# Expert W1/W3 weight transposes moved to a new list of steps, with the waits on the PSUM bank they share adapted

A Trainium2 kernel in raw Bass, reviewed for correctness before it was run.

## The reference

~~~python
import numpy as np
import jax
import jax.numpy as jnp
def _softmax(x, axis=-1):
    return jax.nn.softmax(x, axis=axis)
def _gelu(x):
    return jax.nn.gelu(x, approximate=True)
def _silu(x):
    return jax.nn.silu(x)
def _sigmoid(x):
    return jax.nn.sigmoid(x)
def _layernorm(x, axis=-1, eps=1e-05):
    m = jnp.mean(x, axis=axis, keepdims=True)
    v = jnp.var(x, axis=axis, keepdims=True)
    return (x - m) / jnp.sqrt(v + eps)
def _scatter_add(tgt, idx, src, axis=0):
    return tgt.at[idx].add(src)
def _segment_sum(src, seg, n):
    return jax.ops.segment_sum(src, seg, n)
kernel_name = 'mk_prb_d1_jaxref_r8_77c25b'
def setup_inputs(seed: int=0):
    np.random.seed(seed)
    _w = jnp.asarray
    def _L0_attn_setup():
        import math
        import jax, jax.numpy as jnp
        import numpy as np
        B, L, D, H, DK = (4, 128, 128, 16, 64)
        key = jax.random.key(seed)
        ks = jax.random.split(key, 9)
        s = 0.02
        return {'source': jax.random.normal(ks[0], (B, L, D), dtype=jnp.float32), 'Wq': jax.random.normal(ks[1], (H, D, DK), dtype=jnp.float32) * s, 'bq': jax.random.normal(ks[2], (H, DK), dtype=jnp.float32) * s, 'Wk': jax.random.normal(ks[3], (H, D, DK), dtype=jnp.float32) * s, 'bk': jax.random.normal(ks[4], (H, DK), dtype=jnp.float32) * s, 'Wv': jax.random.normal(ks[5], (H, D, DK), dtype=jnp.float32) * s, 'bv': jax.random.normal(ks[6], (H, DK), dtype=jnp.float32) * s, 'Wc': jax.random.normal(ks[7], (H * DK, D), dtype=jnp.float32) * s, 'bc': jax.random.normal(ks[8], (D,), dtype=jnp.float32) * s}
    _L0_attn_in = _L0_attn_setup()
    def _L0_ffn_setup():
        import jax, jax.numpy as jnp
        import numpy as np
        E = 8
        TOP_K = 2
        ROUTE_SCALE = 1.0
        ALPHA = 1.702
        LIMIT = 7.0
        D = 128
        F = 128
        B, S = (2, 128)
        def swiglu(h):
            g = jnp.minimum(h[..., ::2], LIMIT)
            l = jnp.clip(h[..., 1::2], -LIMIT, LIMIT)
            return g * jax.nn.sigmoid(ALPHA * g) * (l + 1.0)
        if __name__ == '__main__':
            out = reference(**setup_inputs())
            print(out.shape, out.dtype)
        key = jax.random.key(seed)
        ks = jax.random.split(key, 16)
        sd = 1.0 / np.sqrt(D)
        sf = 1.0 / np.sqrt(F)
        return {'x': jax.random.normal(ks[0], (B, S, D), jnp.float32), 'gate_w': jax.random.normal(ks[1], (E, D), jnp.float32) * sd, 'gate_b': jax.random.normal(ks[2], (E,), jnp.float32) * 0.01, 'w1': jax.random.normal(ks[3], (E, 2 * F, D), jnp.float32) * sd, 'b1': jax.random.normal(ks[4], (E, 2 * F), jnp.float32) * 0.01, 'w3': jax.random.normal(ks[5], (E, 2 * F, D), jnp.float32) * sd, 'b3': jax.random.normal(ks[6], (E, 2 * F), jnp.float32) * 0.01, 'w2': jax.random.normal(ks[7], (E, D, F), jnp.float32) * sf, 'b2': jax.random.normal(ks[8], (E, D), jnp.float32) * 0.01, 'sw1': jax.random.normal(ks[9], (2 * F, D), jnp.float32) * sd, 'sb1': jax.random.normal(ks[10], (2 * F,), jnp.float32) * 0.01, 'sw3': jax.random.normal(ks[11], (2 * F, D), jnp.float32) * sd, 'sb3': jax.random.normal(ks[12], (2 * F,), jnp.float32) * 0.01, 'sw2': jax.random.normal(ks[13], (D, F), jnp.float32) * sf, 'sb2': jax.random.normal(ks[14], (D,), jnp.float32) * 0.01}
    _L0_ffn_in = _L0_ffn_setup()
    _d = {'L0_attn_source': _L0_attn_in['source'], 'L0_attn_Wq': _L0_attn_in['Wq'], 'L0_attn_bq': _L0_attn_in['bq'], 'L0_attn_Wk': _L0_attn_in['Wk'], 'L0_attn_bk': _L0_attn_in['bk'], 'L0_attn_Wv': _L0_attn_in['Wv'], 'L0_attn_bv': _L0_attn_in['bv'], 'L0_attn_Wc': _L0_attn_in['Wc'], 'L0_attn_bc': _L0_attn_in['bc'], 'L0_ffn_gate_w': _L0_ffn_in['gate_w'], 'L0_ffn_gate_b': _L0_ffn_in['gate_b'], 'L0_ffn_w1': _L0_ffn_in['w1'], 'L0_ffn_b1': _L0_ffn_in['b1'], 'L0_ffn_w3': _L0_ffn_in['w3'], 'L0_ffn_b3': _L0_ffn_in['b3'], 'L0_ffn_w2': _L0_ffn_in['w2'], 'L0_ffn_b2': _L0_ffn_in['b2'], 'L0_ffn_sw1': _L0_ffn_in['sw1'], 'L0_ffn_sb1': _L0_ffn_in['sb1'], 'L0_ffn_sw3': _L0_ffn_in['sw3'], 'L0_ffn_sb3': _L0_ffn_in['sb3'], 'L0_ffn_sw2': _L0_ffn_in['sw2'], 'L0_ffn_sb2': _L0_ffn_in['sb2']}
    _x0 = _d['L0_attn_source']
    _d['L0_attn_source'] = jax.random.normal(jax.random.fold_in(jax.random.key(seed), 1), (32, 256, 128), dtype=_x0.dtype)
    del _x0
    return _d
def reference(L0_attn_source, L0_attn_Wq, L0_attn_bq, L0_attn_Wk, L0_attn_bk, L0_attn_Wv, L0_attn_bv, L0_attn_Wc, L0_attn_bc, L0_ffn_gate_w, L0_ffn_gate_b, L0_ffn_w1, L0_ffn_b1, L0_ffn_w3, L0_ffn_b3, L0_ffn_w2, L0_ffn_b2, L0_ffn_sw1, L0_ffn_sb1, L0_ffn_sw3, L0_ffn_sb3, L0_ffn_sw2, L0_ffn_sb2):
    def _L0_attn_ref(source, Wq, bq, Wk, bk, Wv, bv, Wc, bc):
        import math
        import jax, jax.numpy as jnp
        import numpy as np
        B, L, D, H, DK = (4, 128, 128, 16, 64)
        Ln = source.shape[1]
        dk = Wq.shape[-1]
        q = jnp.einsum('bld,hdk->bhlk', source, Wq) + bq[None, :, None, :]
        k = jnp.einsum('bld,hdk->bhlk', source, Wk) + bk[None, :, None, :]
        v = jnp.einsum('bld,hdk->bhlk', source, Wv) + bv[None, :, None, :]
        scores = jnp.einsum('bhqd,bhkd->bhqk', q, k) / math.sqrt(dk)
        mask = jnp.triu(jnp.full((Ln, Ln), -jnp.inf, dtype=scores.dtype), k=1)
        attn = jax.nn.softmax(scores + mask, axis=2)
        out = jnp.einsum('bhqk,bhkd->bhqd', attn, v)
        heads = out.transpose(0, 2, 1, 3).reshape(out.shape[0], Ln, -1)
        return heads @ Wc + bc
    def _L0_ffn_ref(x, gate_w, gate_b, w1, b1, w3, b3, w2, b2, sw1, sb1, sw3, sb3, sw2, sb2):
        import jax, jax.numpy as jnp
        import numpy as np
        E = 8
        TOP_K = 2
        ROUTE_SCALE = 1.0
        ALPHA = 1.702
        LIMIT = 7.0
        D = 128
        F = 128
        B, S = (2, 128)
        def swiglu(h):
            g = jnp.minimum(h[..., ::2], LIMIT)
            l = jnp.clip(h[..., 1::2], -LIMIT, LIMIT)
            return g * jax.nn.sigmoid(ALPHA * g) * (l + 1.0)
        if __name__ == '__main__':
            out = reference(**setup_inputs())
            print(out.shape, out.dtype)
        inp_shape = x.shape
        xt = x.reshape(-1, D)
        logits = xt @ gate_w.T
        scores = jax.nn.softmax(logits.astype(jnp.float32), axis=-1)
        biased = scores + gate_b.astype(jnp.float32)
        idx = jax.lax.top_k(biased, TOP_K)[1]
        weights = (jnp.take_along_axis(scores, idx, axis=-1) * ROUTE_SCALE).astype(x.dtype)
        cw = jnp.sum(jax.nn.one_hot(idx, E, dtype=x.dtype) * weights[..., None], axis=1)
        h1 = jnp.einsum('td,efd->etf', xt, w1) + b1[:, None, :]
        h3 = jnp.einsum('td,efd->etf', xt, w3) + b3[:, None, :]
        a = swiglu(h1 * h3)
        y = jnp.einsum('etf,edf->etd', a, w2) + b2[:, None, :]
        routed = jnp.einsum('te,etd->td', cw, y)
        sh = swiglu((xt @ sw1.T + sb1) * (xt @ sw3.T + sb3))
        shared = sh @ sw2.T + sb2
        return (routed + shared).reshape(inp_shape)
    x = L0_attn_source
    xn = _layernorm(x, axis=-1)
    x = x + _L0_attn_ref(xn, L0_attn_Wq, L0_attn_bq, L0_attn_Wk, L0_attn_bk, L0_attn_Wv, L0_attn_bv, L0_attn_Wc, L0_attn_bc) + _L0_ffn_ref(xn, L0_ffn_gate_w, L0_ffn_gate_b, L0_ffn_w1, L0_ffn_b1, L0_ffn_w3, L0_ffn_b3, L0_ffn_w2, L0_ffn_b2, L0_ffn_sw1, L0_ffn_sb1, L0_ffn_sw3, L0_ffn_sb3, L0_ffn_sw2, L0_ffn_sb2)
    return x
_drawn_inputs = setup_inputs
def setup_inputs(seed=0):
    import zlib
    import numpy as np
    out = dict(_drawn_inputs(seed))
    spreads = {}
    factors = {'L0_attn_Wq': 8.0,
     'L0_attn_bq': 64.0,
     'L0_attn_Wk': 8.0,
     'L0_attn_bk': 8.0,
     'L0_attn_Wv': 3.716,
     'L0_attn_bv': 4.507,
     'L0_attn_Wc': 2.904,
     'L0_attn_bc': 3.936,
     'L0_ffn_b1': 8.0,
     'L0_ffn_b3': 8.0,
     'L0_ffn_b2': 23.99,
     'L0_ffn_sb1': 6.761,
     'L0_ffn_sb3': 7.356,
     'L0_ffn_sb2': 8.0}
    for name, (base, spread) in spreads.items():
        noise = np.random.default_rng([zlib.crc32(name.encode()), seed]).standard_normal(out[name].shape)
        drawn = base * np.exp(spread * noise) if base else spread * noise
        out[name] = jnp.asarray(drawn.astype(out[name].dtype))
    for name, factor in factors.items():
        out[name] = (out[name] * factor).astype(out[name].dtype)
    return out
~~~

## The kernel before

This version passed the check below.

Parts that the change does not touch are left out, as marked.

~~~python
from contextlib import ExitStack
import numpy as np
import concourse.bass as bass
from concourse import mybir
ALU = mybir.AluOpType
ACT = mybir.ActivationFunctionType
AX = mybir.AxisListType
F32 = mybir.dt.float32
F32R = mybir.dt.float32r
I32 = mybir.dt.int32
U32 = mybir.dt.uint32
P = 128
H, DK = 16, 64
PAIRS = H // 2
STEPS = PAIRS
E = 8
NE = E + 1
LIMIT = 7.0
ALPHA = 1.702
EPS = 1e-5
MASKED = -1e30
GROUP = 4
XS = 3
HALVES = 2
FIRST_R, END_R = 6, 30
R_PER_SEQ = STEPS - 2
def is_int(v):
    return isinstance(v, int)
def units_before(b):
    if is_int(b) and b <= FIRST_R:
        return 2 * b
    if is_int(b) and b > END_R:
        return 2 * FIRST_R + STEPS * (END_R - FIRST_R) + 2 * (b - END_R)
    return STEPS * b - (STEPS - 2) * FIRST_R
def adds_before(b):
    if is_int(b):
# ... lines 37 to 44 left out
def add_index_of_seq(b):
    late = 3 if not is_int(b) or FIRST_R <= b < END_R else 0
    return adds_before(b + 1) + late
def add_index_of_tile(b, j):
    if j >= 3:
        return adds_before(b + 1) + j - 3
    late = 0 if is_int(b) and b == FIRST_R else 3
    return adds_before(b) + late + 1 + j
class Unit:
    def __init__(self, b, s, end):
        if s < 0:
            b, s = b - 1, s + STEPS
        routing = not is_int(b) or FIRST_R <= b < END_R
        there = not is_int(b) or 0 <= b < end
        self.shared = there and s < 2
        self.routed = there and s >= 2 and routing
        self.there = self.shared or self.routed
        self.tt, self.j, self.b = s, s - 2, b
        self.q = s % 2
        if self.there:
# ... lines 65 to 67 left out
def build(nc, source, Wq, bq, Wk, bk, Wv, bv, Wc, bc, gate_w, gate_b, w1, b1, w3, b3, w2, b2,
          sw1, sb1, sw3, sb3, sw2, sb2, out):
    B, L, D = source.shape
    assert D == P and L == 2 * P
    KT = L // P
    TILES = B * KT
    TOKENS = TILES * P
    GROUPS = TILES // GROUP
    HT = TILES // HALVES
    RT = 2 * HT + E
    assert RT * HALVES == R_PER_SEQ * (END_R - FIRST_R)
    SCALE = float(DK) ** -0.5
    QCOLS = [L - P * kt for kt in range(KT)]
    QOFF = [sum(QCOLS[:kt]) for kt in range(KT)]
    SW = sum(QCOLS)
    HALF_SEQS = B // HALVES
    SCATTERS = 4
    SCATTERS_LATE = 9
    SCATTER_STEPS = -(-2 * HT // SCATTERS)
    STATS_FIRST = 3
    STATS_PARTS = [slice(0, 2 * GROUP * STATS_FIRST), slice(2 * GROUP * STATS_FIRST, TILES)]
    SMALL, CONSTS = 7, 7
    RT_CHOSEN, RT_COUNTED, RT_STEPS = 25, 37, 52
    x_rows = source.rearrange("b l d -> (b l) d")
    out_rows = out.rearrange("b l d -> (b l) d")
    xnT_dram = nc.dram_tensor("xnT_dram", (B, P, 2 * L), F32).ap()
    xn_dram = nc.dram_tensor("xn_dram", (TOKENS + P, P), F32).ap()
    sum_dram = nc.dram_tensor("sum_dram", (TOKENS + P, P), F32).ap()
    slots_dram = [nc.dram_tensor(f"slots_dram{h}", (P * RT, 2), I32).ap() for h in range(HALVES)]
    ctx = ExitStack()
    with ctx:
        def sb(name, shape, dt=F32):
            return ctx.enter_context(nc.sbuf_tensor(name, shape, dt))
        def ps(name):
            return ctx.enter_context(nc.psum_tensor(name, [P, 512], F32))
        def sem(name):
            return ctx.enter_context(nc.semaphore(name))
# ... lines 105 to 111 left out
        wqkv = [sb(f"wqkv{part}", [P, 3, H * DK], F32R) for part in range(2)]
        w13 = [sb(f"w13{part}", [P, NE * 4 * P], F32R) for part in range(2)]
        w2T = sb("w2T", [P, NE * P])
        wc = sb("wc", [P, PAIRS, P])
        gateT = [sb(f"gateT{part}", [P, E], F32R) for part in range(2)]
        b13 = sb("b13", [P, NE * 4 * P], F32R)
        b2r = sb("b2r", [P, NE * P], F32R)
        bv_bb = sb("bv_bb", [P, H * DK])
        bqk = sb("bqk", [P, 2, PAIRS])
# ... lines 121 to 123 left out
        raw_first = sb("raw_first", [P, 2, P])
        bias_rows = [[sb(f"bias13_{k}", [2 * NE, 2 * P], F32R if k else F32),
                      sb(f"bias2_{k}", [NE, P], F32R if k else F32)] for k in range(3)]
        xs = sb("xs", [P, XS, 2 * GROUP, P])
        stats = sb("stats", [P, XS, 2 * GROUP, 6])
# ... lines 129 to 196 left out
        gate_hi = sem("gate_hi")
        w2T_ready = sem("w2T_ready")
        wT_hi = sem("wT_hi")
        wT_lo = sem("wT_lo")
        qkv_hi = sem("qkv_hi")
        weights_ready = sem("weights_ready")
# ... lines 203 to 221 left out
        counted = sem("counted")
        scattered = [sem(f"scattered{h}") for h in range(HALVES)]
        slots_in = [sem(f"slots_in{h}") for h in range(HALVES)]
        first_xT = sem("first_xT")
        xT_in = [sem(f"xT_in{i}") for i in range(2)]
        qk_proj = sem("qk_proj")
        qk_ready = sem("qk_ready")
        scores_done = sem("scores_done")
        masked = sem("masked")
        probs_ready = sem("probs_ready")
        rdenom_done = sem("rdenom_done")
        v_proj = sem("v_proj")
        v_biased = sem("v_biased")
        v_scaled = sem("v_scaled")
        av_done = sem("av_done")
        heads_ready = sem("heads_ready")
        wc_done = sem("wc_done")
        y_ready = sem("y_ready")
        added = sem("added")
        slot_ready = sem("slot_ready")
        xu_in = [sem(f"xu_in{i}") for i in range(2)]
        xuT_done = sem("xuT_done")
        xuT_hi = sem("xuT_hi")
        xuT_lo = sem("xuT_lo")
        h_done = sem("h_done")
        h1_copied = sem("h1_copied")
        hgl_done = sem("hgl_done")
        g_ready = sem("g_ready")
        l_ready = sem("l_ready")
        tanh_done = sem("tanh_done")
        tg_done = sem("tg_done")
        a_ready = sem("a_ready")
        aT_done = sem("aT_done")
        aT_ready = sem("aT_ready")
        yu_done = sem("yu_done")
        yu_ready = sem("yu_ready")
        out_stored = sem("out_stored")
        waits_apart = sem("waits_apart")
        def apart(eng):
            eng.sem_inc(waits_apart, 1)
        def unit(b, s):
            return Unit(b, s, B)
        def group_at(b, s, late):
            if not is_int(b):
                return None
            k = STEPS * b + s - late
            g = k // 2 + 1
            return g if k >= 0 and k % 2 == 0 and g < GROUPS else None
        def half_at(b, s, late):
            if not is_int(b):
                return None
            for h in range(HALVES):
                if STEPS * b + s == 2 * (GROUPS // HALVES * (h + 1) - 2) + 3 + late:
                    return h
            return None
        def w13_raw(e):
            return raw[:, 3 if e == E else 2 + e % 2, 0:4 * P].rearrange("p (w u d) -> p w u d", w=2, u=2)
        w2_raw = raw[:, 0, :].rearrange("p (e f) -> p e f", e=E)
        sw2_raw, gate_raw = raw_first[:, 0, :], raw_first[0:E, 1, :]
        def stats_at(b, s):
            k = STEPS * b + s if is_int(b) else 0
            return STATS_FIRST + k // 2 if k % 2 and k // 2 < GROUPS // 2 - STATS_FIRST else None
        def w13_at(b, s):
            return 4 * b + s - 3 if is_int(b) and b < E // 4 and 3 <= s < 7 else None
        def w2_at(b, s):
            return b if is_int(b) and b < E // 4 and s == 2 else None
        weight_of_slot = slot[:, :, 1:2].bitcast(F32)
        block = ctx.enter_context(nc.Block())
        def main_loop(eng, sequence):
            for i in range(FIRST_R // 2 + 1):
                for par in range(2):
                    sequence(i, par)
            with eng.Fori(FIRST_R // 2 + 1, END_R // 2) as i:
                for par in range(2):
                    sequence(i, par)
            for i in range(END_R // 2, B // 2):
                for par in range(2):
                    sequence(i, par)
        @block.sync
        def _(sp):
            raw13, raw2 = bias_rows[0]
            for w, (routed, shared) in enumerate(((b1, sb1), (b3, sb3))):
                sp.dma_start(raw13[w * NE:w * NE + E, :], routed).then_inc(bias_raw_in, 16)
                sp.dma_start(raw13[w * NE + E:w * NE + NE, :], shared.rearrange("(a f) -> a f", a=1)).then_inc(bias_raw_in, 16)
            sp.dma_start(raw2[0:E, :], b2).then_inc(bias_raw_in, 16)
            sp.dma_start(raw2[E:NE, :], sb2.rearrange("(a f) -> a f", a=1)).then_inc(bias_raw_in, 16)
            for i, w in enumerate((Wq, Wk, Wv)):
                sp.dma_start(raw[:, i, :].rearrange("p (h k) -> p h k", h=H), w.rearrange("h d k -> d h k")).then_inc(raw_qkv_in, 16)
            def load_w13(e):
                for w, (routed, shared) in enumerate(((w1, sw1), (w3, sw3))):
                    src = routed[e] if e < E else shared
                    sp.dma_start(w13_raw(e)[:, w], src.rearrange("(u p) d -> p u d", p=P)).then_inc(raw_13_in[1 if e == E else e % 2], 16)
            load_w13(E)
            sp.dma_start(sw2_raw, sw2).then_inc(first_raw_in, 16)
            sp.dma_start(gate_raw, gate_w).then_inc(first_raw_in, 16)
            sp.dma_start(wc[:, :, :], Wc.rearrange("(c p) n -> p c n", p=P)).then_inc(small_in, 16)
            for j, bias in enumerate((bq, bk)):
                sp.dma_start(bqk[:, j, :], bias.rearrange("(c u) k -> (u k) c", u=2), allow_slow_non_contiguous=True).then_inc(small_in, 16)
            sp.dma_start(gate_bb[:, :], gate_b.rearrange("(a e) -> a e", a=1).to_broadcast([P, E])).then_inc(small_in, 16)
            for k, bias in enumerate((bc, sb2)):
                sp.dma_start(out_bias[:, k, :], bias.rearrange("(a e) -> a e", a=1).to_broadcast([P, P])).then_inc(small_in, 16)
            sp.dma_start(bv_bb[:, :], bv.rearrange("h k -> (h k)").rearrange("(a n) -> a n", a=1).to_broadcast([P, H * DK])).then_inc(small_in, 16)
            def load_x(g):
                sp.dma_start(xg[:, g % 2], x_rows[g * GROUP * P:(g + 1) * GROUP * P].rearrange("(t p) d -> p t d", p=P)).then_inc(xg_in[g % 2], 16)
            load_x(0)
            load_x(1)
            sp.wait_ge(zeroed, 2)
            sp.wait_ge(bias_hi, 2)
            sp.wait_ge(bias_lo, 2)
            for part, row in enumerate((0, 32)):
                p13, p2 = bias_rows[1 + part]
                for w in range(2):
                    sp.dma_start(b13[row:row + 1, :].bitcast(F32).rearrange("p (e w f) -> p e w f", e=NE, w=2)[:, :, w, :],
                                 p13[w * NE:(w + 1) * NE, :].bitcast(F32)).then_inc(bias_in, 16)
                sp.dma_start(b2r[row:row + 1, :].bitcast(F32).rearrange("p (e d) -> p e d", e=NE), p2[:, :].bitcast(F32)).then_inc(bias_in, 16)
            sp.wait_ge(zeroed_dve, 1)
            sp.dma_start(xn_dram[TOKENS:TOKENS + P, :], zeros[:, :]).then_inc(sum_init, 16)
            sp.dma_start(sum_dram[TOKENS:TOKENS + P, :], zeros[:, :]).then_inc(sum_init, 16)
            def store_xn(g):
                sp.wait_ge(xn_done, g + 1)
                sp.dma_start(xn_dram[g * GROUP * P:(g + 1) * GROUP * P].rearrange("(t p) d -> p t d", p=P), xg[:, g % 2]).then_inc(xn_stored[g % 2], 16)
            def store_xnT(g):
                sp.wait_ge(xnT_lo, g + 1)
                for part in range(2):
                    n = GROUP // KT
                    dst = xnT_dram[g * n:(g + 1) * n].rearrange("s p (a l) -> p s a l", a=2)[:, :, part]
# ... lines 348 to 369 left out
            for b in range(FIRST_R):
                for s in range(STEPS):
                    g = group_at(b, s, 0)
                    if g is not None:
# ... lines 374 to 379 left out
                    if g is not None:
                        store_xnT(g)
                    if STEPS * b + s in (6, 8, 10, 12):
                        init_sum((STEPS * b + s - 6) // 2)
                    e = w13_at(b, s)
                    if e is not None and e + 2 < E:
                        sp.wait_ge(wT_done, e + 2)
# ... lines 387 to 415 left out
        def _(pool):
# ... lines 417 to 437 left out
            def scatter_slots(h, part, first):
# ... lines 439 to 442 left out
                n0 = (part - late) * SCATTERS + late * SCATTERS // 2
                n1 = n0 + (SCATTERS // 2 if part >= first else SCATTERS)
                for n in range(n0, min(n1, 2 * HT)):
                    c, t = divmod(n, HT)
                    pool.indirect_dma_start(
# ... lines 448 to 464 left out
            def before_add(n):
                if is_int(n) and n == 0:
                    pool.wait_ge(sum_init, 16 * 6)
                else:
                    pool.wait_ge(added, 16 * n)
                    apart(pool)
# ... lines 471 to 482 left out
            def sequence(i, par):
                b = 2 * i + par
                for s in range(STEPS):
                    nxt = unit(b, s + 2)
                    if s + 2 < STEPS and nxt.routed:
                        gather(nxt)
                    u = unit(b, s - 3)
# ... lines 490 to 493 left out
                    for part in range(2 * SCATTER_STEPS):
                        h = half_at(b, s, SCATTERS_LATE + part)
                        if h is not None:
                            scatter_slots(h, part, STEPS * (FIRST_R - b) - s + part)
            main_loop(pool, sequence)
            add_seq(B - 1, 1)
        @block.scalar
        def _(act):
# ... lines 502 to 505 left out
            def split_w13(e, bank):
                act.wait_ge(wT_done, 1 if e == E else e + 2)
                for w in range(2):
                    ins = act.activation(w13[0][:, (4 * e + 2 * w) * P:(4 * e + 2 * w + 2) * P].rearrange("p (two j) -> p two j", two=2),
                                         bank[:, 2 * P * w:2 * P * (w + 1)].rearrange("p (j two) -> p two j", two=2), ACT.Copy)
                ins.then_inc(wT_hi, 1)
            def halve_w2(e, n, bank, k):
                act.wait_ge(w2T_done, k)
                act.activation(w2T[:, e * P:(e + n) * P], bank[:, 0:n * P], ACT.Copy, scale=0.5).then_inc(w2T_ready, 1)
            def take_root(part):
                act.wait_ge(moments_done, part + 1)
# ... lines 517 to 568 left out
            def weigh(u):
                act.wait_ge(yu_done, u.r + 1)
                if not is_int(u.r) or u.r >= 2:
                    b, j = (u.b, u.j - 2) if u.j >= 2 else (u.b - 1, u.j + R_PER_SEQ - 2)
                    act.wait_ge(added, 16 * (add_index_of_tile(b, j) + 1))
                act.activation(yu[:, u.q, :], p_t[:, 2 * P:3 * P], ACT.Copy, scale=weight_of_slot[:, u.j, :]).then_inc(yu_ready, 1)
            def sequence(i, par):
                b = 2 * i + par
                for s in range(STEPS):
                    if s + 1 < PAIRS:
                        qk_evac(b, s + 1)
# ... lines 580 to 582 left out
                    u = unit(b, s + 1)
                    if s + 1 < STEPS and u.routed:
                        split_xu(u)
                    if unit(b, s - 1).there:
                        evac_aT(unit(b, s - 1))
                    if unit(b, s).there:
                        copy_h1(unit(b, s))
                    if w13_at(b, s) is not None:
                        split_w13(w13_at(b, s), p_h)
                    if w2_at(b, s) is not None:
                        halve_w2(4 * w2_at(b, s), 4, p_h, w2_at(b, s) + 2)
# ... lines 594 to 598 left out
                    if not (is_int(b) and b == 0 and s == 0):
                        heads_evac(*((b, s - 1) if s else (b - 1, PAIRS - 1)))
                    g = group_at(b, s, 1)
                    if g is not None:
# ... lines 603 to 606 left out
                    g = stats_at(b, s)
                    if g is not None and g + XS < GROUPS // 2:
                        load_stats(g + XS)
                    if g == GROUPS // 2 - 1:
                        take_root(1)
                    h = half_at(b, s, 2)
                    if h is not None:
                        act.wait_ge(gate_sub, h + 1)
                        act.activation(score[:, :, :], score[:, :, :], ACT.Exp).then_inc(gate_exp, 1)
            split_xnT(0)
            act.wait_ge(xnT_hi, 1)
            for par in range(2):
                act.activation(xT[par][:, 0, :], xnT[0][:, 0, par * L:(par + 1) * L].bitcast(F32), ACT.Copy).then_inc(first_xT, 1)
            qk_evac(0, 0)
            copy_logits(0)
            main_loop(act, sequence)
            heads_evac(B - 1, PAIRS - 1)
        @block.tensor
        def _(pe):
            def three(dst, stat, mov, start, stop, **kw):
                pe.matmul(dst, stat[0], mov[0], start=start, stop=False, **kw)
                pe.matmul(dst, stat[1], mov[0], start=False, stop=False, **kw)
                return pe.matmul(dst, stat[0], mov[1], start=False, stop=stop, **kw)
            def turn_w13(e, bank):
                if e < E:
                    pe.wait_ge(wT_lo, e + 1)
                pe.wait_ge(raw_13_in[1 if e == E else e % 2], 32 if e == E else 32 * (e // 2 + 1 + e % 2))
                for w in range(2):
                    for u in range(2):
                        ins = pe.transpose(bank[:, (2 * w + u) * P:(2 * w + u + 1) * P], w13_raw(e)[:, w, u, :], ident[:, :])
                ins.then_inc(wT_done, 1)
            def turn_w2(k):
                pe.wait_ge(raw_w2_in, 16)
                for e in range(4):
                    ins = pe.transpose(p_h[:, e * P:(e + 1) * P], w2_raw[:, 4 * k + e, :], ident[:, :])
                ins.then_inc(w2T_done, 1)
            pe.wait_ge(consts, 3)
            turn_w13(E, p_s[0])
            pe.wait_ge(first_raw_in, 32)
            pe.transpose(p_t[:, 0:P], sw2_raw, ident[:, :])
            pe.transpose(p_t[:, P:P + E], gate_raw, ident[0:E, 0:E]).then_inc(w2T_done, 1)
            def wait_turned(b, s):
                if STEPS * b + s >= 1:
                    pe.wait_ge(aT_ready, units_before(b) + min(s, 2))
            def turn_xn(g, b, s):
                pe.wait_ge(xn_done, g + 1)
                if g >= 1:
                    pe.wait_ge(logits_ready, g)
                wait_turned(b, s)
                for t in range(GROUP):
                    ins = pe.transpose(p_t[:, t * P:(t + 1) * P], xg[:, g % 2, t, :], ident[:, :])
                ins.then_inc(xnT_done, 1)
            def gate(g, b, s):
                pe.wait_ge(xnT_lo, g + 1)
                wait_turned(b, s)
                for t in range(GROUP):
                    cols = slice(t * P, (t + 1) * P)
                    ins = three(p_t[:, t * E:(t + 1) * E], [xnT[k][:, g % 2, cols] for k in range(2)],
                                [gateT[k][:, :] for k in range(2)], start=True, stop=True, skip_group_check=True)
                ins.then_inc(gate_done, 1)
            def count_tokens(h, b):
                pe.wait_ge(hgl_done, units_before(b + 1))
                pe.wait_ge(rt, RT_STEPS * h + RT_CHOSEN)
                m = chosen[:, :, :].rearrange("p t e -> p (t e)")
                pe.matmul(p_h[:, 0:HT * E], before[:, :], m, start=True, stop=True, skip_group_check=True)
                pe.matmul(p_h[:, HT * E:2 * HT * E], ones[:, :], m, start=True, stop=True, skip_group_check=True).then_inc(counted, 1)
            def turn_xu(u, b, s):
                pe.wait_ge(xu_in[u.j % 2], 16 * ((u.r - u.j % 2) // 2 + 1) if is_int(u.r) else 8 * (u.r - u.j % 2) + 16)
                pe.wait_ge(heads_ready, PAIRS * b + s - 1)
                pe.transpose(p_o[:, L:L + P], xu[:, u.j % 2, :], ident[:, :]).then_inc(xuT_done, 1)
            def unit_in(u, par):
                if not (is_int(u.n) and u.n == 0):
                    pe.wait_ge(hgl_done, u.n)
                if u.tt == 0 and is_int(u.b) and 0 < u.b <= E // 4:
                    pe.wait_ge(wT_lo, 4 * u.b + 1)
                for h in range(HALVES):
                    if u.tt == 0 and is_int(u.b) and h in [half_at(u.b - 1, s, 6) for s in range(2, STEPS)]:
                        pe.wait_ge(rt, RT_STEPS * h + RT_COUNTED)
                if u.shared:
                    stat = [xT[par][:, k, u.tt * P:(u.tt + 1) * P] for k in range(2)]
                    w, bias = [w[:, E * 4 * P:] for w in w13], b13[:, E * 4 * P:]
                else:
                    pe.wait_ge(xuT_lo, u.r + 1)
                    stat = [xuT[k][:, u.q, :] for k in range(2)]
                    at = bass.ds(expert[u.j] * (4 * P), 4 * P)
                    w, bias = [w[:, at] for w in w13], b13[:, at]
                three(p_h[:, :], stat, w, start=True, stop=False)
                pe.matmul(p_h[:, :], ones2[:, :], bias, start=False, stop=True).then_inc(h_done, 1)
            def unit_turn(u, b, s):
                pe.wait_ge(a_ready, u.n + 1)
                g = group_at(b, s, 2)
                if g is not None:
                    pe.wait_ge(xnT_lo, g + 1)
                g = group_at(b, s, 3)
                if g is not None:
                    pe.wait_ge(logits_ready, g + 1)
                if unit(b, s - 3).routed:
                    pe.wait_ge(yu_ready, unit(b, s - 3).r + 1)
                pe.transpose(p_t[:, P:2 * P], act_a[:, u.q, :], ident[:, :]).then_inc(aT_done, 1)
            def unit_out(u, b, s):
                pe.wait_ge(aT_ready, u.n + 1)
                nxt = unit(b, s - 1)
                if nxt.there:
                    pe.wait_ge(aT_ready, nxt.n + 1)
                if u.shared:
                    pe.matmul(p_acc[:, u.tt * P:(u.tt + 1) * P], aT[:, u.q, :], w2T[:, E * P:], start=False, stop=False,
                              skip_group_check=True)
                else:
                    at = bass.ds(expert[u.j] * P, P)
                    dst = p_t[:, 2 * P:3 * P]
                    pe.matmul(dst, aT[:, u.q, :], w2T[:, at], start=True, stop=False, skip_group_check=True)
                    pe.matmul(dst, ones2[:, :], b2r[:, at], start=False, stop=True, skip_group_check=True).then_inc(yu_done, 1)
            def project_qk(b, p, par):
                if p == 0:
                    if is_int(b) and b < 2:
                        pe.wait_ge(first_xT, 4)
                    else:
                        pe.wait_ge(xT_in[par], 16 * ((b - par) // 2) if is_int(b) else 8 * (b - par))
                if not (is_int(b) and b == 0 and p == 0):
                    pe.wait_ge(qk_ready, PAIRS * b + p)
                for j in range(2):
                    ins = three(p_qk[:, j * L:(j + 1) * L], [w[:, j, p * P:(p + 1) * P] for w in wqkv],
                                [xT[par][:, k, :] for k in range(2)], start=True, stop=True)
                ins.then_inc(qk_proj, 1)
            def scores(b, p):
                pe.wait_ge(qk_ready, PAIRS * b + p + 1)
                for hh in range(2):
                    if not (is_int(b) and b == 0 and p == 0):
                        pe.wait_ge(masked, 2 * (PAIRS * b + p) + hh - 1)
                    rows = slice(DK * hh, DK * (hh + 1))
                    for kt in range(KT):
                        ins = pe.matmul(p_s[hh][:, QOFF[kt]:QOFF[kt] + QCOLS[kt]],
                                        qk[rows, p % 2, 1, kt * P:(kt + 1) * P], qk[rows, p % 2, 0, kt * P:L],
                                        start=True, stop=True, skip_group_check=True)
                    ins.then_inc(scores_done, 1)
            def project_v(b, g, par):
                if not (is_int(b) and b == 0 and g == 0):
                    pe.wait_ge(v_biased, PAIRS // 2 * b + g)
                cols = slice(g * 2 * P, (g + 1) * 2 * P)
                for kt in range(KT):
                    dst = p_v[:, kt * 2 * P:(kt + 1) * 2 * P]
                    ins = three(dst, [xT[par][:, k, kt * P:(kt + 1) * P] for k in range(2)],
                                [w[:, 2, cols] for w in wqkv], start=True, stop=True)
                ins.then_inc(v_proj, 1)
            def values(b, p, turned):
                pe.wait_ge(v_scaled, PAIRS * b + p + 1)
                if turned:
                    pe.wait_ge(xuT_lo, turned.r + 1)
                if not (is_int(b) and b == 0 and p == 0):
                    pe.wait_ge(heads_ready, PAIRS * b + p)
                for kt in range(KT):
                    for hh in range(2):
                        rows = slice(DK * hh, DK * (hh + 1))
                        ins = pe.matmul(p_o[rows, kt * P:L], vs[:, p % 2, kt, rows],
                                        probs[:, p % 2, hh, QOFF[kt]:QOFF[kt] + QCOLS[kt]],
                                        start=(kt == 0), stop=(kt == KT - 1), skip_group_check=True)
                ins.then_inc(av_done, 1)
            def out_projection(b, p):
                pe.wait_ge(heads_ready, PAIRS * b + p + 1)
                if p == 0 and not (is_int(b) and b == 0):
                    pe.wait_ge(y_ready, b)
                for tt in range(KT):
                    ins = pe.matmul(p_acc[:, tt * P:(tt + 1) * P], headsT[:, p % 2, tt * P:(tt + 1) * P], wc[:, p, :],
                                    start=(p == 0 and tt == 0), stop=False, skip_group_check=True)
                ins.then_inc(wc_done, 1)
            def pair_before(b, s, late):
                if s >= late:
                    return b, s - late
                return None if is_int(b) and b == 0 else (b - 1, s - late + PAIRS)
            expert = [None] * R_PER_SEQ
            def load_expert(r, j):
                expert[j] = pe.value_load(tile_expert[0:1, bass.ds(r, 1)], min_val=0, max_val=E - 1)
            def sequence(i, par):
                b = 2 * i + par
                r0 = R_PER_SEQ * (b - FIRST_R)
                for s in range(STEPS):
                    scores(b, s)
                    h = half_at(b, s, 6)
                    if h is not None:
                        count_tokens(h, b)
                    u, out_u, nxt = unit(b, s), unit(b, s - 2), unit(b, s + 1)
                    if s + 1 == STEPS or not nxt.routed:
                        nxt = None
                    if u.routed:
                        if is_int(u.r) and u.r % RT == 0:
                            pe.wait_ge(rt, RT_STEPS * (u.r // RT + 1))
                        load_expert(u.r, u.j)
                    if out_u.routed and s < 2:
                        load_expert(out_u.r, out_u.j)
                    if nxt:
                        turn_xu(nxt, b, s)
                    if unit(b, s - 1).there:
                        unit_turn(unit(b, s - 1), b, s)
                    if u.there:
                        unit_in(u, par)
                    if w2_at(b, s) is not None:
                        pe.wait_ge(hgl_done, units_before(b + 1))
                        turn_w2(w2_at(b, s))
                    if w13_at(b, s) is not None:
                        pe.wait_ge(w2T_ready, w13_at(b, s) // 4 + 2)
                        turn_w13(w13_at(b, s), p_h)
                    if s + 2 < PAIRS:
                        project_qk(b, s + 2, par)
                    elif not (is_int(b) and b == B - 1):
                        project_qk(b + 1, s + 2 - PAIRS, 1 - par)
                    if s % 2 and s + 1 < STEPS:
                        project_v(b, (s + 1) // 2, par)
                    elif s % 2 and not (is_int(b) and b == B - 1):
                        project_v(b + 1, 0, 1 - par)
                    if pair_before(b, s, 2):
                        out_projection(*pair_before(b, s, 2))
                    if out_u.there:
                        unit_out(out_u, b, s)
                    g = group_at(b, s, 1)
                    if g is not None:
                        turn_xn(g, b, s)
                    g = group_at(b, s, 2)
                    if g is not None:
                        gate(g, b, s)
                    if pair_before(b, s, 1):
                        values(*pair_before(b, s, 1), nxt)
            turn_xn(0, 0, 0)
            pe.wait_ge(weights_ready, 3)
            pe.wait_ge(bias_in, 16 * 6)
            pe.wait_ge(small_in, 16 * SMALL)
            project_qk(0, 0, 0)
            gate(0, 0, 0)
            project_qk(0, 1, 0)
            project_v(0, 0, 0)
            main_loop(pe, sequence)
            out_projection(B - 1, PAIRS - 2)
            values(B - 1, PAIRS - 1, None)
            out_projection(B - 1, PAIRS - 1)
        @block.vector
        def _(dve):
            dve.memset(zeros[:, :], 0.0).then_inc(zeroed_dve, 1)
            dve.memset(ones2[:, :].bitcast(F32), 0.0).then_inc(zeroed_dve, 1)
            dve.wait_ge(zeroed_dve, 2)
            for row in (0, 32):
                dve.memset(ones2[row:row + 1, :].bitcast(F32), 1.0)
            dve.memset(ones[:, :].bitcast(F32), 1.0)
            for e in range(E):
                dve.memset(first_key[:, e:e + 1], float(E - e))
            dve.memset(restart[:, :, 1:], 1.0)
            dve.memset(restart[:, :, 0:1], 0.0).then_inc(weights_ready, 1)
            dve.wait_ge(bias_raw_in, 16 * 6)
            def by_parity(t, k):
                return t[:, :].rearrange("p (j two) -> p two j", two=2) if k == 0 else t[:, :]
            def as_parity(t, k):
                return t[:, :].rearrange("p (two j) -> p two j", two=2) if k == 0 else t[:, :]
            for k in range(2):
                dve.tensor_copy(as_parity(bias_rows[1][k], k), by_parity(bias_rows[0][k], k)).then_inc(bias_hi, 1)
            for k in range(2):
                dve.wait_ge(bias_hi, k + 1)
                dve.tensor_tensor(as_parity(bias_rows[2][k], k), by_parity(bias_rows[0][k], k), as_parity(bias_rows[1][k], k).bitcast(F32),
                                  ALU.subtract).then_inc(bias_lo, 1)
            dve.wait_ge(consts, 3)
            dve.tensor_copy(before[:, :], before_f[:, :])
            def statistics(g):
                dve.wait_ge(xs_in[g % XS], 16 * (g // XS + 1))
                for t in range(2 * GROUP):
                    ins = dve.bn_stats(stats[:, g % XS, t, :], xs[:, g % XS, t, :])
# ... lines 869 to 882 left out
            def split_w13(e, bank):
                dve.wait_ge(wT_hi, 1 if e == E else e + 2)
                for w in range(2):
                    def halves(t):
                        return t[:, (4 * e + 2 * w) * P:(4 * e + 2 * w + 2) * P].rearrange("p (two j) -> p two j", two=2)
                    ins = dve.tensor_tensor(halves(w13[1]), bank[:, 2 * P * w:2 * P * (w + 1)].rearrange("p (j two) -> p two j", two=2),
                                            halves(w13[0]).bitcast(F32), ALU.subtract)
                ins.then_inc(wT_lo, 1)
            for g in range(STATS_FIRST):
                ins = statistics(g)
# ... lines 893 to 982 left out
            def place_second(h):
# ... lines 984 to 986 left out
                then(dve.tensor_reduce(tile_e[:, :], end_cmp[:, :, :], AX.X, ALU.add))
                then(dve.tensor_scalar(tile_expert[:, h * RT:(h + 1) * RT], tile_e[:, :], float(E - 1), None, ALU.min))
                assert k[0] == RT_STEPS * (h + 1), k[0]
            routing_stages = (None, subtract_max, None, gate_softmax, choose_first, choose_second, place, place_first, place_second)
            def mask_and_max(b, p):
                for hh in range(2):
# ... lines 993 to 997 left out
                    for kt in range(KT):
                        cols = slice(QOFF[kt], QOFF[kt] + QCOLS[kt])
                        ins = dve.tensor_tensor_reduce(out=masked_s[:, p % 2, hh, cols], in0=p_s[hh][:, cols],
                                                       in1=mask[:, 0:QCOLS[kt]], scale=-SCALE, scalar=-MASKED,
                                                       op0=ALU.add, op1=ALU.min, accum_out=neg_max[:, p % 2, hh, kt:kt + 1])
                    ins.then_inc(masked, 1)
            def bias_values(b, g):
# ... lines 1005 to 1022 left out
            def unit_product(u):
                dve.wait_ge(h1_copied, u.n + 1)
                dve.tensor_tensor(hgl[:, u.q, :], p_h[:, 2 * P:4 * P], h1[:, u.q, :], ALU.mult).then_inc(hgl_done, 1)
                dve.wait_ge(hgl_done, u.n + 1)
                dve.tensor_scalar(gmin[:, u.q, :], hgl[:, u.q, 0:P], LIMIT, None, ALU.min).then_inc(g_ready, 1)
                dve.tensor_scalar(lclip[:, u.q, :], hgl[:, u.q, P:2 * P], LIMIT, -LIMIT, ALU.min, ALU.max).then_inc(l_ready, 1)
            def unit_gate(u):
                dve.wait_ge(tanh_done, u.n + 1)
# ... lines 1031 to 1043 left out
            def sequence(i, par):
                b = 2 * i + par
                for s in range(STEPS):
                    if s == 2 and not (is_int(b) and b == 0):
                        finish(b - 1, 1 - par)
                    mask_and_max(b, s)
                    if s + 1 < STEPS and unit(b, s + 1).routed:
                        split_xu(unit(b, s + 1))
                    if w13_at(b, s) is not None:
                        split_w13(w13_at(b, s), p_h)
                    if unit(b, s).there:
                        unit_product(unit(b, s))
# ... lines 1056 to 1085 left out
_INS = ["source", "Wq", "bq", "Wk", "bk", "Wv", "bv", "Wc", "bc"], ["gate_w", "gate_b", "w1", "b1", "w3", "b3", "w2", "b2",
        "sw1", "sb1", "sw3", "sb3", "sw2", "sb2"]
def kernel(**inputs):
# ... lines 1089 to 1094 left out
    args = [nc.dram_tensor(n, a.shape, F32, kind="ExternalInput").ap() for n, a in arrays.items()]
    out = nc.dram_tensor("out_0", arrays["in_L0_attn_source"].shape, F32, kind="ExternalOutput").ap()
# ... lines 1097 to 1099 left out
~~~

## The change

The transposes and hi/lo splits of the eight routed experts' W1/W3 weights ran in two bursts of four consecutive steps, in sequences 0 and 1. The change spreads them over three sequences through an explicit list, `w13_steps`, so each burst weighs less on the steps around it. The waits that guard bank `p_h` follow. `unit_in` counts the splits scheduled before its sequence, `count_tokens` waits until all nine weight splits are finished, and the `w2T_ready` target is capped because only sequences 0 and 1 turn W2.

~~~diff
--- before.py
+++ after.py
@@ -280,10 +280,11 @@
         sw2_raw, gate_raw = raw_first[:, 0, :], raw_first[0:E, 1, :]
         def stats_at(b, s):
             k = STEPS * b + s if is_int(b) else 0
             return STATS_FIRST + k // 2 if k % 2 and k // 2 < GROUPS // 2 - STATS_FIRST else None
+        w13_steps = (3, 4, 6, 11, 12, 14, 19, 21)
         def w13_at(b, s):
-            return 4 * b + s - 3 if is_int(b) and b < E // 4 and 3 <= s < 7 else None
+            return w13_steps.index(STEPS * b + s) if is_int(b) and STEPS * b + s in w13_steps else None
         def w2_at(b, s):
             return b if is_int(b) and b < E // 4 and s == 2 else None
         weight_of_slot = slot[:, :, 1:2].bitcast(F32)
         block = ctx.enter_context(nc.Block())
@@ -665,8 +666,9 @@
                                 [gateT[k][:, :] for k in range(2)], start=True, stop=True, skip_group_check=True)
                 ins.then_inc(gate_done, 1)
             def count_tokens(h, b):
                 pe.wait_ge(hgl_done, units_before(b + 1))
+                pe.wait_ge(wT_lo, NE)
                 pe.wait_ge(rt, RT_STEPS * h + RT_CHOSEN)
                 m = chosen[:, :, :].rearrange("p t e -> p (t e)")
                 pe.matmul(p_h[:, 0:HT * E], before[:, :], m, start=True, stop=True, skip_group_check=True)
                 pe.matmul(p_h[:, HT * E:2 * HT * E], ones[:, :], m, start=True, stop=True, skip_group_check=True).then_inc(counted, 1)
@@ -676,10 +678,10 @@
                 pe.transpose(p_o[:, L:L + P], xu[:, u.j % 2, :], ident[:, :]).then_inc(xuT_done, 1)
             def unit_in(u, par):
                 if not (is_int(u.n) and u.n == 0):
                     pe.wait_ge(hgl_done, u.n)
-                if u.tt == 0 and is_int(u.b) and 0 < u.b <= E // 4:
-                    pe.wait_ge(wT_lo, 4 * u.b + 1)
+                if u.tt == 0 and is_int(u.b) and 0 < u.b <= 3:
+                    pe.wait_ge(wT_lo, sum(k < STEPS * u.b for k in w13_steps) + 1)
                 for h in range(HALVES):
                     if u.tt == 0 and is_int(u.b) and h in [half_at(u.b - 1, s, 6) for s in range(2, STEPS)]:
                         pe.wait_ge(rt, RT_STEPS * h + RT_COUNTED)
                 if u.shared:
@@ -802,9 +804,9 @@
                     if w2_at(b, s) is not None:
                         pe.wait_ge(hgl_done, units_before(b + 1))
                         turn_w2(w2_at(b, s))
                     if w13_at(b, s) is not None:
-                        pe.wait_ge(w2T_ready, w13_at(b, s) // 4 + 2)
+                        pe.wait_ge(w2T_ready, min(b, 1) + 2)
                         turn_w13(w13_at(b, s), p_h)
                     if s + 2 < PAIRS:
                         project_qk(b, s + 2, par)
                     elif not (is_int(b) and b == B - 1):
~~~

## The check

The check is the build for the chip, then a run in the instruction-level simulator with its race detector on. The run must end, and the outputs must be finite and agree with the reference within bounds. The ways it can end:

A. it passes
B. a data race: two accesses to the same memory (SBUF, PSUM or DRAM) that nothing orders, a PSUM bank conflict among them
C. a semaphore race: a wait that different increments can meet, or an increment or clear that is not ordered with a wait and can change what the wait sees
D. deadlock or hang: instructions wait on each other for ever, whether the build finds the cycle, the simulator stops, or the run times out
E. NaN or inf turns up in an output or on the way
F. wrong values: finite, but they differ from the reference by more than the check allows
G. a read of memory that was never written or still holds another tile's data, or an access out of bounds
H. the build refuses the kernel: no space, an operand or instruction that the hardware rules do not allow, or a check of the builder such as low-precision accumulation
I. the chip stops the program with an error

## The review, before the run

**Schedule.** With STEPS = 8, `w13_steps` puts experts 0 to 7 at (b,s) = (0,3), (0,4), (0,6), (1,3), (1,4), (1,6), (2,3), (2,5). All four engines use the same `w13_at`. All of these b are static integers, because the dynamic loop starts at i = 4.

**Raw weight slots, safe.** SP loads expert e+2 at the step of e, after `sp.wait_ge(wT_done, e + 2)`. The last load, expert 7, is issued at step 14. The PE targets on `raw_13_in` depend only on e, so they are unchanged.

**w2T_ready, safe.** W2 is turned at b = 0 and b = 1, so the count ends at 3. `min(b, 1) + 2` gives 2, 3, 3. The old `w13_at // 4 + 2` would have asked for only 2 at expert 3, so the new form is needed.

**p_h, unit_in against the splits, safe.** The new sum gives 3+1 = 4 at b = 1, 6+1 = 7 at b = 2 and 8+1 = 9 at b = 3. These are exactly the splits queued before each sequence.

**p_h, units of sequence 2 against expert 6, safe.** No `turn_w2` runs at b = 2, so its `hgl_done` wait is missing before step 19. At (2,2), however, `unit_turn` waits `a_ready >= u.n + 1` for unit (2,1). That result is downstream of `unit_product`, and so of both reads of `p_h`.

**p_h between experts, safe.** `pe.wait_ge(wT_lo, e + 1)` holds each transpose until DVE has read the previous one. ACT's read precedes DVE's through `wT_hi`.

**p_h, count_tokens against expert 7, the doubtful place.** B = 32 and KT = 2 give TILES = 64 and GROUPS = 16. `half_at(b, s, 6)` matches `2 * (8 * (h + 1) - 2) + 3 + 6`, which is 21 for h = 0 and 37 for h = 1. Step 21 is (2,5), which is also expert 7's step.

In PE's `sequence`, the order within a step is `scores(b, s)`, then `count_tokens(h, b)`, and only much later `turn_w13(w13_at(b, s), p_h)`. At step 21 `count_tokens` now executes `pe.wait_ge(wT_lo, NE)` with NE = 9.

`wT_lo` rises by one per DVE `split_w13`. The shared expert brings it to 1 and experts 0 to 6 bring it to 8. The ninth increment is expert 7's own split:

- DVE `split_w13(7)` waits `wT_hi >= 9`.
- ACT `split_w13(7)` waits `wT_done >= 9`.
- The ninth `wT_done` comes from PE's `turn_w13(7)`, which stands behind the blocked wait in the same stream.

The cycle is PE to ACT to DVE to PE, with no other source for the ninth increment. The Trainium skill, "TensorE: Matmul & The Clock Gate", says matmuls stay in program order and only weight loads are pulled ahead, so the transpose cannot overtake. ACT and DVE then stop inside step 21, and whatever depends on later PE steps starves.

Deleting the wait would not repair the step. `turn_w13(7)` would overwrite the counts in `p_h` with no wait on their DVE reader, since nothing at that point waits for `RT_COUNTED`. Expert 7 has to sit before step 21, for example at step 20, where the new wait would be met. The alternative is to run it after the counts have been read.

**Earlier failures.** Up to step 20 no unordered `p_h` access was found, and the added waits there are satisfiable. The step list changes no shape, dtype or numeric expression, and all splits stand before the first routed unit at b = 6. The hidden lines could hold another user of `raw`, but they cannot supply another `wT_lo` increment without breaking the existing `e + 1` targets.

The least trusted place is `pe.wait_ge(wT_lo, NE)` in `count_tokens` at step 21.

A 2%, B 2%, C 1%, D 93%, E 0.3%, F 0.7%, G 0.4%, H 0.4%, I 0.2%

Forecast: D

## The result

The version deadlocked.

~~~text
DeadlockException: Deadlock detected!
simulate(): machine quiescent with 23 timeline(s) still parked — deadlock:
  core 0 I-1837: parked on SemWait { wait: SyncWait { sync_type: semaphore, id: 113, ant_name: Some("wT_done"), wait_mode: sem_ge_imm, wait_value: Some(9), wait_reg: None }, receive_overhead_ns: 8 }
  core 0 I-1838: parked on DeviceAcquire { device: Engine { engine: Activation, component: WAIT_STAGE }, role: OTHER, parts: DeviceParts { mask: 65535, mode: 0 } }
  core 0 I-1840: parked on DeviceAcquire { device: Engine { engine: Activation, component: WAIT_STAGE }, role: OTHER, parts: DeviceParts { mask: 65535, mode: 0 } }
  core 0 I-1841: parked on DeviceAcquire { device: Engine { engine: Activation, component: WAIT_STAGE }, role: OTHER, parts: DeviceParts { mask: 65535, mode: 0 } }
  core 0 I-1843: parked on DeviceAcquire { device: Engine { engine: Activation, component: WAIT_STAGE }, role: OTHER, parts: DeviceParts { mask: 65535, mode: 0 } }
  core 0 I-212: parked on SemWait { wait: SyncWait { sync_type: semaphore, id: 137, ant_name: Some("xnT_lo"), wait_mode: sem_ge_imm, wait_value: Some(12), wait_reg: None }, receive_overhead_ns: 0 }
  core 0 I-379: parked on SemWait { wait: SyncWait { sync_type: semaphore, id: 142, ant_name: Some("rt"), wait_mode: sem_ge_imm, wait_value: Some(52), wait_reg: None }, receive_overhead_ns: 8 }
  core 0 I-4430: parked on SemWait { wait: SyncWait { sync_type: semaphore, id: 118, ant_name: Some("wT_lo"), wait_mode: sem_ge_imm, wait_value: Some(9), wait_reg: None }, receive_overhead_ns: 12 }
  core 0 I-8953: parked on SemWait { wait: SyncWait { sync_type: semaphore, id: 117, ant_name: Some("wT_hi"), wait_mode: sem_ge_imm, wait_value: Some(9), wait_reg: None }, receive_overhead_ns: 7 }
  core 0 I-8954: parked on DeviceAcquire { device: Engine { engine: DVE, component: WAIT_STAGE }, role: OTHER, parts: DeviceParts { mask: 65535, mode: 0 } }
  core 0 I-8956: parked on DeviceAcquire { device: Engine { engine: DVE, component: WAIT_STAGE }, role: OTHER, parts: DeviceParts { mask: 65535, mode: 0 } }
  core 0 I-8958: parked on DeviceAcquire { device: Engine { engine: DVE, component: WAIT_STAGE }, role: OTHER, parts: DeviceParts { mask: 65535, mode: 0 } }
  core 0 I-8960: parked on DeviceAcquire { device: Engine { engine: DVE, component: WAIT_STAGE }, role: OTHER, parts: DeviceParts { mask: 65535, mode: 0 } }
  core 0 I-8962: parked on DeviceAcquire { device: Engine { engine: DVE, component: WAIT_STAGE }, role: OTHER, parts: DeviceParts { mask: 65535, mode: 0 } }
[cut]
~~~

## The repair

A later version passed the same check. Against the failing version:

~~~diff
--- before.py
+++ after.py
@@ -275,19 +275,19 @@
                     return h
             return None
         def w13_raw(e):
             return raw[:, 3 if e == E else 2 + e % 2, 0:4 * P].rearrange("p (w u d) -> p w u d", w=2, u=2)
         w2_raw = raw[:, 0, :].rearrange("p (e f) -> p e f", e=E)
         sw2_raw, gate_raw = raw_first[:, 0, :], raw_first[0:E, 1, :]
         def stats_at(b, s):
             k = STEPS * b + s if is_int(b) else 0
             return STATS_FIRST + k // 2 if k % 2 and k // 2 < GROUPS // 2 - STATS_FIRST else None
-        w13_steps = (3, 4, 6, 11, 12, 14, 19, 21)
+        w13_steps = (3, 4, 6, 11, 12, 14, 19, 20)
         def w13_at(b, s):
             return w13_steps.index(STEPS * b + s) if is_int(b) and STEPS * b + s in w13_steps else None
         def w2_at(b, s):
             return b if is_int(b) and b < E // 4 and s == 2 else None
         weight_of_slot = slot[:, :, 1:2].bitcast(F32)
         block = ctx.enter_context(nc.Block())
         def main_loop(eng, sequence):
             for i in range(FIRST_R // 2 + 1):
                 for par in range(2):
~~~

## Why

**The lines that cause it.** Two edits meet in one step. `w13_steps = (3, 4, 6, 11, 12, 14, 19, 21)` puts the last expert, index 7, at step 21, which is (b, s) = (2, 5). The new `pe.wait_ge(wT_lo, NE)` in `count_tokens` asks for nine finished splits. `count_tokens` runs where `half_at(b, s, 6)` matches. With GROUPS = 16 that is 2·(8·1 − 2) + 3 + 6 = 21 for h = 0 and 37 for h = 1.

**Order in the code.** In PE's `sequence`, one step issues `scores(b, s)`, then `count_tokens(h, b)`, and later `turn_w13(w13_at(b, s), p_h)`. At step 21 the waiter therefore stands ahead of the transpose of expert 7 in PE's own stream.

**Count.** The shared expert brings `wT_lo` to 1. Experts 0 to 6, the last of them at step 19, bring it to 8. The ninth increment is DVE's split of expert 7. The chain behind it is as follows.

- DVE waits for `wT_hi` ≥ e + 2 = 9.
- ACT waits for `wT_done` ≥ e + 2 = 9.
- The ninth `wT_done` belongs to `turn_w13(7)`, behind the PE wait.

So PE waits for DVE, DVE for ACT, and ACT for a PE instruction that PE cannot reach.

**The message.** Its three central lines are these waits: `wT_lo` at 9, `wT_hi` at 9 and `wT_done` at 9. The value 9 on `wT_lo` also occurs in `unit_in` at b = 3 and in `count_tokens` at step 37. Both come after `turn_w13(7)` in PE's stream, and the unmet `wT_done` shows that PE never got that far. The parked instruction I-4430 is therefore the wait of step 21. SP's shown waits on `wT_done` reach at most 7, and the instructions numbered just after I-1837 are parked on Activation, so the wait for 9 is ACT's split.

The entries on `WAIT_STAGE` of Activation and DVE are instructions queued behind the two stopped ones. The wait for `xnT_lo` ≥ 12 needs group 11, which PE turns at step 21 after the blocked place. The wait for `rt` ≥ 52 needs the end of routing for half 0, which comes after the counts. Both are consequences.

**The repair.** It changes one number, 21 to 20. PE, ACT and DVE take the step from `w13_at`, so the transpose and both splits move together to (2, 4).

At step 20 PE's `turn_w13(7)` waits for `wT_lo` ≥ 8, which expert 6 at step 19 supplies. Its raw data were requested at step 14, the step of expert 5. ACT and DVE then split expert 7 in their own step 20, before anything that depends on PE's step 21. When PE reaches `count_tokens`, the ninth increment is on its way.

This cures the cycle and does not merely silence the check. The added wait stays and does its work: the count matmuls overwrite `p_h` only after DVE has read expert 7 out of it. The old schedule did not need it: its last expert stood at step 14, and the b = 2 wait in `unit_in` for 9 came before the counts. In the new schedule that wait asks for 7; whether the `rt` wait in `count_tokens` would by itself order the counts after expert 7's split at step 20 cannot be told from the lines shown.

**Not involved.** The sum in `unit_in` and the cap `min(b, 1) + 2` on `w2T_ready` are unchanged in the passing version. Neither takes part in the cycle.

**Not settled.** Removing the wait and leaving expert 7 at step 21 was not run. From the code, the transpose would then overwrite the counts in `p_h` with no shown PE wait for their reader in between. The message is cut after 14 of 23 entries, and the engine that waits for `rt` ≥ 52 is not identified.

## On a chip

It would hang on a chip too, since three engines each wait for a semaphore value that only an instruction behind another of those waits can supply. This rests on the code's instruction order and on the Trainium skill, "Debugging Trainium Hangs", which names an unsatisfiable set of semaphore waits as a cause of kernel hangs. No run on a chip is shown.

## The review in hindsight

The review was right. The deciding step was to work out `half_at(b, s, 6)` as 21 for h = 0, see that 21 is also in `w13_steps`, and then look at the order inside one step of PE's `sequence`. It placed `count_tokens` ahead of `turn_w13` before following the semaphores.

It then counted `wT_lo` to 8 without expert 7 and named the waits for 9 on `wT_hi` and `wT_done`. All three appear in the tool's message. Its remark that an earlier step such as 20 would satisfy the new wait is what the repair does.

Its second remark, that deleting the wait would leave the counts in `p_h` exposed, follows from the PE code shown but was not run.

## What to carry to other kernels

When a schedule of producers is moved and a new wait is added for all of them, find the step of the last producer and the step of the earliest waiter. If the waiter's step is the earlier one, or they share a step, read the order of calls on each engine, because a wait for a total must not stand ahead, in the same engine's stream, of an instruction in the chain to the last increment. Count the increments available at that exact place, not at the end of the step.
